# A change to a kernel

A Trainium2 kernel in raw Bass for eight cores. Each change is traced through the code before it is run; then its result is given, and at the end why.

## The inputs

From the reference program:

~~~python
kernel_name = 'mk_seq_preln_d1_jaxref_1024_004a15'
def setup_inputs(seed: int = 0):
    np.random.seed(seed)
    _w = jnp.asarray
    def _L0_attn_setup():
        import jax, jax.numpy as jnp
        import numpy as np
        key = jax.random.key(seed)
        ks = jax.random.split(key, 6)
        B, S, E, N, D = (2, 2048, 1024, 16, 64)
        x = jax.random.normal(ks[0], (B, S, E), dtype=jnp.float32)
        proj_weight = jax.random.normal(ks[1], (E, N, D), dtype=jnp.float32) / jnp.sqrt(float(E))
        attn_weight = jax.random.normal(ks[2], (N, D, D), dtype=jnp.float32) * 0.02
        value_weight = jax.random.normal(ks[3], (N, D, D), dtype=jnp.float32) * 0.02
        lim = 1.0 / np.sqrt(E)
        out_w = jax.random.uniform(ks[4], (E, E), dtype=jnp.float32, minval=-lim, maxval=lim)
        out_b = jax.random.uniform(ks[5], (E,), dtype=jnp.float32, minval=-lim, maxval=lim)
        return {'x': x, 'proj_weight': proj_weight, 'attn_weight': attn_weight, 'value_weight': value_weight, 'out_w': out_w, 'out_b': out_b}
    _L0_attn_in = _L0_attn_setup()
    def _L0_ffn_setup():
        import jax, jax.numpy as jnp
        import numpy as np
        HIDDEN = 1024
        INNER = 4096
        def _weight_quant(w):
            scale = 1.0 / jnp.clip(jnp.mean(jnp.abs(w)), 1e-05)
            wq = jnp.clip(jnp.round(w * scale), -1.0, 1.0) / scale
            return w + jax.lax.stop_gradient(wq - w)
        def _act_quant(x):
            scale = 127.0 / jnp.clip(jnp.max(jnp.abs(x), axis=-1, keepdims=True), 1e-05)
            xq = jnp.clip(jnp.round(x * scale), -128.0, 127.0) / scale
            return x + jax.lax.stop_gradient(xq - x)
        def _bitlinear(x, w):
            return jnp.einsum('bsi,oi->bso', _act_quant(x), _weight_quant(w))
        key = jax.random.key(seed)
        k0, k1, k2, k3 = jax.random.split(key, 4)
        x = jax.random.normal(k0, (4, 2048, HIDDEN), dtype=jnp.float32)
        w_gate = jax.random.normal(k1, (INNER, HIDDEN), dtype=jnp.float32) / np.sqrt(HIDDEN)
        w_up = jax.random.normal(k2, (INNER, HIDDEN), dtype=jnp.float32) / np.sqrt(HIDDEN)
        w_down = jax.random.normal(k3, (HIDDEN, INNER), dtype=jnp.float32) / np.sqrt(INNER)
        return {'x': x, 'w_gate': w_gate, 'w_up': w_up, 'w_down': w_down}
    _L0_ffn_in = _L0_ffn_setup()
    _d = {
        "L0_attn_x": _L0_attn_in["x"],
        "L0_attn_proj_weight": _L0_attn_in["proj_weight"],
        "L0_attn_attn_weight": _L0_attn_in["attn_weight"],
        "L0_attn_value_weight": _L0_attn_in["value_weight"],
        "L0_attn_out_w": _L0_attn_in["out_w"],
        "L0_attn_out_b": _L0_attn_in["out_b"],
        "L0_ffn_w_gate": _L0_ffn_in["w_gate"],
        "L0_ffn_w_up": _L0_ffn_in["w_up"],
        "L0_ffn_w_down": _L0_ffn_in["w_down"],
    }
    _x0 = _d["L0_attn_x"]
    _d["L0_attn_x"] = jax.random.normal(jax.random.fold_in(jax.random.key(seed), 1), (4, 4096, 1024), dtype=_x0.dtype)
    del _x0
    return _d
~~~

## The kernel

This version passes the check below. Parts that the changes do not touch are left out, as marked.

~~~python
import numpy as np
import concourse.bass as bass
import concourse.mybir as mybir
from concourse.bass_utils import run_bass_kernel_spmd
from contextlib import ExitStack
F32 = mybir.dt.float32
BF16 = mybir.dt.bfloat16
F16 = mybir.dt.float16
F8 = mybir.dt.float8e4
ALU = mybir.AluOpType
AFT = mybir.ActivationFunctionType
AX = mybir.AxisListType
M23 = 1.5 * 2.0**23
LAM = 64.0 / 63.0
QS = 63.0 / 4096
KQ = QS / 16
S, E = 4096, 1024
SEQ = 2048
INNER = 4096
NP = 8
NB = 8
NT = 32
NRC = 32
NBK = 32
NIT = NBK * NRC
NTT = SEQ // 128
NIB = INNER // 512
NCH = 24
BATCH = []
for _n in range(NBK):
    _it = _n * NRC
    for _k in range(12):
        BATCH.append((_it, 2 if _k % 3 == 2 else 3))
        _it += BATCH[-1][1]
NBT = len(BATCH)
FIRST = ([("q", 0, k) for k in range(4)] +
         [("mht", 0), ("vb", 7), ("mt", 0), ("mhb", 0), ("ws",), ("mb", 0)])
JOB_AT = {2: ("mht", 1), 5: ("mhb", 1)}
for _p in range(1, NP):
    _jobs = ([("q", _p, k) for k in range(4)] + [("mt", _p), ("mb", _p)] +
             [("v", _p, k) for k in range(8)])
    for _k, _j in enumerate(_jobs):
        JOB_AT[48 * (_p - 1) + 3 * (2 + _k) + 2] = _j
for _k in range(16):
    JOB_AT[48 * 7 + 3 * _k + 2] = ("w", _k // 2, _k % 2)
JOB_AT[53] = ("wd",)
JOB_NO = {j: i for i, j in enumerate(FIRST + [JOB_AT[t] for t in sorted(JOB_AT)])}
NPC = 18
CHUNKS = list(range(16, 24)) + list(range(16)) + [24, 25] + list(range(16, 24))
SIDE = [(j, i, w) for j, c in enumerate(CHUNKS) for i in range(2)
        for w in (("size",) if j < 8 else ("round", "sign") if c < NCH else ("split",))]
SIDE_AT = {3 * (_u * 123 // len(SIDE)) + 2: _x for _u, _x in enumerate(SIDE)}
LOAD_AT = {t + 1: (j + 1, i) for t, (j, i, w) in SIDE_AT.items()
           if w != "round" and j + 1 < len(CHUNKS)}
STORE_AT = {t + 1: CHUNKS[j] for t, (j, i, w) in SIDE_AT.items() if w == "sign" and i == 1}
PROJ_CHUNK = [24, 25] + list(range(16))
def size_step(u):
    return 2 + 20 * u // 13
def passes(s):
    return [u for u in range(2 * NPC) if size_step(u) == s]
def pieces_at(s):
    return [u for u in range(2 * NPC) if (size_step(u - 4) + 1 if u >= 4 else -1) == s]
def jobs_before(t):
    return len(FIRST) + sum(1 for u in JOB_AT if u < t)
def stores(s):
    return 4 if s % 8 < 2 else 2
def stored_before(s):
    return sum(stores(u) for u in range(min(s, 64)) if u % 4 == s % 4)
def tile_after(s):
    if s < 0 or s % 2:
        return None
    r = 4 * (s // 8 + 1) + (s % 8) // 2
    return r if r < NT else None
def build_program():
    nc = bass.Bass("TRN2", target_bir_lowering=False)
    x_full = nc.dram_tensor("x_full", [S, E], F32, kind="ExternalInput").ap()
    pw_h = nc.dram_tensor("pw", [E, E], F32, kind="ExternalInput").ap()
    awp_h = nc.dram_tensor("awp", [8 * 128, 64], F32, kind="ExternalInput").ap()
    vwt_h = nc.dram_tensor("vwt", [8 * 128, 64], F32, kind="ExternalInput").ap()
    owT_h = nc.dram_tensor("owT", [E, E], F32, kind="ExternalInput").ap()
    ob_h = nc.dram_tensor("ob", [1, E], F32, kind="ExternalInput").ap()
    wgT_h = nc.dram_tensor("wgT", [E, INNER], F32, kind="ExternalInput").ap()
    wuT_h = nc.dram_tensor("wuT", [E, INNER], F32, kind="ExternalInput").ap()
    wdT_h = nc.dram_tensor("wdT", [INNER, E], F32, kind="ExternalInput").ap()
    id32_h = nc.dram_tensor("id32", [128, 128], F32, kind="ExternalInput").ap()
    idbf_h = nc.dram_tensor("idbf", [128, 128], F16, kind="ExternalInput").ap()
    msk_h = nc.dram_tensor("msk", [8, 16], F32, kind="ExternalInput").ap()
    y_h = nc.dram_tensor("y", [SEQ, E], F32, kind="ExternalOutput").ap()
    h_d = nc.dram_tensor("h_d", [NP, 2, 2, 64, S], F16, kind="Internal").ap()
    at_d = nc.dram_tensor("at_d", [NTT, 128, NP, 2, 128], F16, kind="Internal").ap()
    rc_d = nc.dram_tensor("rc_d", [NBK, 2, 512], F32, kind="Internal").ap()
    wgq_h = nc.dram_tensor("wgq", [128, NIB, 8, 512], F8, kind="Internal").ap()
    wuq_h = nc.dram_tensor("wuq", [128, NIB, 8, 512], F8, kind="Internal").ap()
    wdq_h = nc.dram_tensor("wdq", [128, 32, E], F8, kind="Internal").ap()
    def w_chunk(c):
        if c < 8:
            return wgT_h[c * 128:(c + 1) * 128, :]
        if c < 16:
            return wuT_h[(c - 8) * 128:(c - 7) * 128, :]
        if c < 24:
            return wdT_h[(c - 16) * 512:(c - 15) * 512, :].rearrange("(t q) n -> q t n", q=128)
        return owT_h[(c - 24) * 512:(c - 23) * 512, :].rearrange("(t q) n -> q t n", q=128)
    es = ExitStack()
    sem = lambda n: es.enter_context(nc.semaphore(n))
    def alloc(st, n, s, d):
        return st.enter_context(nc.sbuf_tensor(n, s, d))
    def psum(st, n, d=F32, w=512):
        return st.enter_context(nc.psum_tensor(n, [128, w], d))
# ... lines 109 to 111 left out
    ones32 = alloc(es, "ones32", [128, 128], F32)
    onesb = alloc(es, "onesb", [128, 2, 32], BF16)
    msk = alloc(es, "msks", [8, 16], F32)
    eps_t = alloc(es, "eps_t", [128, 1], F32)
# ... lines 116 to 157 left out
    with ExitStack() as p2:
# ... lines 159 to 163 left out
        w32 = alloc(p2, "w32", [128, 3, 2, 1536], F32)
        wlo = alloc(p2, "wlo", [128, 3, 2, 1536], BF16)
        vv.append(alloc(p2, "vv1", [128, 2, NRC, 128], F16))
        qq.append(alloc(p2, "qq1", [128, 2, SEQ], F16))
# ... lines 168 to 170 left out
        ps = psum(p2, "ps", F32, 6 * 512)
        psm = psum(p2, "psm")
        av = psum(p2, "av")
    sums = rbc
# ... lines 175 to 220 left out
    def g_rows(j):
        return f_gT2 if j == NTT - 1 else f_gT
    vv32 = vv[0].rearrange("q h c n -> q (h c n)").bitcast(F32)
    hb32 = hb.bitcast(F32)
# ... lines 225 to 230 left out
    def bank(b):
        return ps[:, b * 512:(b + 1) * 512]
    def score(hx, m):
        o = hx * (3072 - 512 * m)
        return ps[:, o:o + m * 512]
    def raw_pw(u):
        return pw_in[u % 8][:, (u // 8) * 512:(u // 8) * 512 + 512]
    def x_row(i):
        return (xr if i % 4 < 2 else xr2)[:, i % 2, :]
    d_id = sem("d_id"); d_c = sem("d_c"); v_c = sem("v_c"); d_bd = sem("d_bd"); g_bd0 = sem("g_bd0")
    g_bd = sem("g_bd"); g_bq = sem("g_bq")
# ... lines 242 to 250 left out
    d_raw = [sem(f"d_raw{i}") for i in range(4)]; a_wa = sem("a_wa")
    v_as = sem("v_as"); v_mh = sem("v_mh"); t_ms = sem("t_ms"); v_ms = sem("v_ms")
    d_hb = [sem("d_hb0"), sem("d_hb1")]
    t_v0 = sem("t_v0"); v_v0 = sem("v_v0")
    t_s = sem("t_s"); a_e = sem("a_e"); v_wl = sem("v_wl"); t_av = sem("t_av")
    v_sm = sem("v_sm"); t_al = sem("t_al"); v_ae = sem("v_ae"); d_t = sem("d_t"); v_rc = sem("v_rc")
    d_rs = sem("d_rs"); d_rb = sem("d_rb"); v_at = sem("v_at")
    a_au = sem("a_au"); v_ah = sem("v_ah"); d_ah = sem("d_ah")
# ... lines 259 to 272 left out
    q_bank = [bank(2), bank(1), bank(3), bank(0)]
    job_bank = {("mht", 0): bank(0), ("mhb", 0): bank(1), ("mt", 0): bank(2), ("ws",): bank(0),
                ("mb", 0): bank(3), ("vb", 7): ps16[:, 1024:2048]}
    def turned(i, c):
        if c < 0:
            return 5 * i - 3 if i else 1
        return 5 * i + c + 3 if i < NTT - 1 else 5 * i + c + 2
    def job_out(j):
        return q_bank[j[2]] if j[:2] == ("q", 0) else job_bank.get(j, bank(3))
    def q_stage(p, k):
        if p:
            return qst
        return xa.bitcast(F16)[:, k, 0:1024].rearrange("q (l n) -> q l n", l=2)
    blk = es.enter_context(nc.Block())
    @blk.sync
    def _(sy):
        def load_x(r):
            if r >= 4:
                sy.wait_ge(v_ln, r - 3)
            sy.dma_start(out=xa[:, r % 4, :],
                         in_=x_full[r * 128:(r + 1) * 128, :]).then_inc(d_xa[r % 4], 16)
# ... lines 294 to 310 left out
        for s in range(-1, 64):
# ... lines 312 to 318 left out
            for u in pieces_at(s):
                c, i = PROJ_CHUNK[u // 2], u % 2
                if u >= 4:
                    sy.wait_ge(a_wa, u - 3)
                src = w_chunk(c)[:, 2048 * i:2048 * i + 2048] if c < 16 else w_chunk(c)[:, 2 * i:2 * i + 2, :]
                sy.dma_start(out=raw[u // 2 % 2][:, 2048 * i:2048 * i + 2048],
                             in_=src).then_inc(d_raw[u % 4], 16)
        def load_hb(p):
            sy.dma_start(out=hb[:, p % 2],
                         in_=h_d[p].rearrange("h l d s -> (l d) h s")).then_inc(d_hb[p % 2], 16)
        def load_piece(j, i):
            c, cp = CHUNKS[j], CHUNKS[j - 1] if j else None
            if cp is None:
                sy.wait_ge(a_wa, 2 * NPC)
            elif j <= 8:
                sy.wait_ge(a_wd, 2 * (j - 1) + i + 1)
            elif cp < NCH:
                sy.wait_ge(a_tq, 2 * cp + i + 1)
            else:
                sy.wait_ge(v_ow, 4 * (cp - NCH) + 2 * i + 2)
            o = slice(i * 2048, (i + 1) * 2048)
            src = w_chunk(c)[:, o] if c < 16 else w_chunk(c)[:, 2 * i:2 * i + 2, :]
            sy.dma_start(out=raw[0][:, o], in_=src).then_inc(d_rp[i], 16)
        def gather_sums(n):
            sy.wait_ge(v_sm, n + 1)
            for g in range(4):
                sy.dma_start(out=t16[:, 4 * g:4 * g + 4],
                             in_=sums[32 * g:32 * g + 1, :]).then_inc(d_t, 16)
        def spread_recips(n):
            sy.wait_ge(v_rc, n + 1)
            sy.dma_start(out=rc_d[n].rearrange("h (q c) -> q h c", c=4),
                         in_=rcp[:].rearrange("q (h c) -> q h c", h=2)
                         ).then_inc(d_rs, 16)
            sy.wait_ge(d_rs, 16 * (n + 1))
            for hx in range(2):
                sy.dma_start(out=rbc[64 * hx:64 * hx + 64, :],
                             in_=rc_d[n, hx:hx + 1, :].partition_broadcast(64)
                             ).then_inc(d_rb, 16)
        for i in range(2):
            load_piece(0, i)
        for t in range(NBT):
# ... lines 360 to 362 left out
            if n == 30 and bt == 0:
                sy.wait_ge(t_av, 48 * 7)
                sy.wait_ge(d_ah, 16 * 29)
                for i in range(2):
# ... lines 367 to 388 left out
        spread_recips(NBK - 1)
        sy.wait_ge(t_av, NBT)
        for ib in range(2, NIB):
            sy.dma_start(out=f_wu[:, ib], in_=wuq_h[:, ib]).then_inc(d_wu[ib], 16)
# ... lines 393 to 414 left out
    def _(gp):
        gp.memset(vwf[:], 0.0)
        gp.drain().then_inc(g_bd0, 1)
        gp.wait_ge(d_bd, 64)
        gp.tensor_copy(bdv[:, 0], vwf[:])
        gp.drain()
        gp.tensor_tensor(bdv[:, 1], vwf[:], bdv[:, 0], ALU.subtract)
        gp.drain().then_inc(g_bd, 1)
        def split_aw():
            gp.wait_ge(v_q2, 3)
            gp.tensor_scalar(bdq[:], awf[:], s12[:, 0:1], None, ALU.mult)
            gp.drain()
            gp.wait_ge(a_sq, 18)
            gp.tensor_scalar(awf[:], awf[:], s12[:, 1:2], None, ALU.mult)
            gp.drain()
            gp.tensor_tensor(bdq[:], awf[:], bdq[:], ALU.subtract)
            gp.drain().then_inc(g_bq, 1)
        def spread_q(p, k):
            gp.wait_ge(v_ms, JOB_NO["q", p, k] + 1)
            for hx in range(2):
                for l in range(2):
                    gp.dma_start(out=qq[p % 2][64 * l:64 * l + 64, hx, k * 512:(k + 1) * 512],
                                 in_=q_stage(p, k)[64 * hx:64 * hx + 64, l, :]).then_inc(d_qq, 16)
        for s in range(64):
            b, p = s // 8, s % 8
            cols = slice(b * 512, (b + 1) * 512)
            gp.wait_ge(v_hl, s + 1)
            for hx in range(2):
                src = hst[64 * hx:64 * hx + 64, s % 4]
                if p < 2:
                    for l in range(2):
                        gp.dma_start(out=hb[64 * l:64 * l + 64, p, hx, cols],
                                     in_=src[:, l, :]).then_inc(d_hs[s % 4], 16)
                else:
                    gp.dma_start(out=h_d[p, hx].rearrange("l d s -> d l s")[:, :, cols],
                                 in_=src).then_inc(d_hs[s % 4], 16)
            if s == 28:
                split_aw()
            if 57 <= s < 61:
                spread_q(0, s - 57)
        def store_ternary(c):
            m = c // 8
            gp.wait_ge(a_tq, 2 * c + 2)
            if c < 16:
                dst = (wgq_h, wuq_h)[m][:, :, c % 8, :]
                gp.dma_start(out=dst, in_=qb[:].rearrange("q (b n) -> q b n", n=512)
                             ).then_inc(o_wq, 16)
            else:
                t0 = 4 * (c - 16)
                gp.dma_start(out=wdq_h[:, t0:t0 + 4, :],
                             in_=qb[:].rearrange("q (b n) -> q b n", n=E)
                             ).then_inc(o_wq, 16)
        def store_rows(n):
            p, sc = n // 4, n % 4
            gp.wait_ge(v_ah, n + 1)
            gp.dma_start(out=at_d[4 * sc:4 * sc + 4, :, p].rearrange("t q l c -> q t (l c)"),
                         in_=ahl[:].rearrange("q t l c -> q t (l c)")
                         ).then_inc(d_ah, 16)
        def x_bias(i):
            gp.wait_ge(d_x[i % 4], 16 * (i // 4 + 1))
            gp.tensor_tensor(x_row(i), x_row(i), obb[:], ALU.add).then_inc(g_xb, 1)
        for t in range(NBT):
            n, bt = t // 12, t % 12
            if t - 1 in JOB_AT and JOB_AT[t - 1][0] == "q":
                spread_q(*JOB_AT[t - 1][1:])
            if n and bt == 10:
                store_rows(n - 1)
            if t in STORE_AT:
                store_ternary(STORE_AT[t])
            if t == 12 * (NBK - 1) + 9:
                gp.wait_ge(d_ob, 16)
                x_bias(0)
                x_bias(1)
        store_rows(NBK - 1)
        x_bias(2)
        x_bias(3)
# ... lines 491 to 497 left out
        for k in range(4):
            gp.wait_ge(d_y[k], 16 * (4 if k < 3 else 3))
        gp.wait_ge(d_yl, 32)
    @blk.tensor
    def _(te):
# ... lines 503 to 515 left out
        def turn_block(b, out):
            for i in range(8):
                o = b * 512 + (i % 4) * 128
                mm = te.transpose(out[:, i * 128:(i + 1) * 128], hb[:, 0, i // 4, o:o + 128], idb[:])
            return mm
        def job(kind, p=0, k=0, t=None):
            j = (kind, p, k)[:{"ws": 1, "wd": 1, "q": 3, "w": 3, "v": 3}.get(kind, 2)]
            if t is not None:
                te.wait_ge(a_e, 2 * t)
            elif kind == "q":
                te.wait_ge(a_ht, NT)
                te.wait_ge(v_lt, NT)
            elif kind != "ws":
                te.wait_ge(v_ms, JOB_NO[j])
            out = job_out(j)
            if kind == "q":
                if p == 0:
                    te.wait_ge(g_bq, 1)
                    if k == 3:
                        te.wait_ge(v_v0, 7)
                    te.wait_ge(d_hs[0], 16 * stored_before(28))
                elif k == 0 and p == 1:
                    te.wait_ge(d_hs[1], 16 * stored_before(61))
                elif k == 0:
                    te.wait_ge(d_hb[p % 2], 16 * (p // 2))
                for hx in range(2):
                    mm = te.matmul(out[64 * hx:64 * hx + 64, :], bdq[:, 2 * p + hx, :],
                                   hb[:, p % 2, hx, k * 512:(k + 1) * 512],
                                   start=True, stop=True, tile_position=(0, 64 * hx))
            elif kind == "v":
                for i in range(8):
                    rc = 8 * (k % 4) + i
                    mm = te.transpose(ps16[:, 3072 + 128 * i:3072 + 128 * (i + 1)],
                                      hb[:, p % 2, k // 4, rc * 128:(rc + 1) * 128], idb[:])
            elif kind == "vb":
                te.wait_ge(d_hs[0], 16 * stored_before(60))
                mm = turn_block(p, out)
            elif kind == "w":
                te.wait_ge(v_ow, 8)
                for i, (vl, o) in enumerate(((0, ow_hi), (0, ow_lo), (1, ow_hi))):
                    mm = te.matmul(out, bdv[:, vl, p, :], o[:, p, k * 512:(k + 1) * 512],
                                   start=(i == 0), stop=(i == 2))
            elif kind == "mt":
                te.wait_ge(v_ms, JOB_NO["q", p, 3] + 1)
                mm = te.transpose(out[0:4, 0:128], mq[:], id32[:])
            elif kind == "mb":
                mm = te.matmul(out[:, 0:8], ones32[0:4, :], mrhs[0:4, 0:8],
                               start=True, stop=True)
            elif kind == "ws":
                te.wait_ge(v_as, 1)
                mm = te.matmul(out[:, 0:2], ones32[:], asum3[:, 0:2], start=True, stop=True)
            elif kind == "wd":
                te.wait_ge(v_wd, 1)
                mm = te.matmul(out[:, 0:1], ones32[:], asum3[:, 2:3], start=True, stop=True)
            elif kind == "mht":
                te.wait_ge(v_mh, p + 1)
                mm = te.transpose(out[0:8, 0:128], mh[:], id32[:])
            else:
                mm = te.matmul(out[:, 0:16], ones32[0:8, :], mrhs[:], start=True, stop=True)
            mm.then_inc(t_ms, 1)
        def scores(t, hx):
            if t >= NBT:
                return
            it, m = BATCH[t]
            p, sc = it // 128, (it // 32) % 4
            if t % 48 == 0 and hx == 0:
                te.wait_ge(v_ms, JOB_NO["mb", p] + 1)
                te.wait_ge(d_qq, 256 * (p + 1))
            if t == 0:
                te.wait_ge(d_hs[0], 16 * stored_before(60))
            if t == 0 and hx:
                te.wait_ge(v_hl, 62)
            if t:
                te.wait_ge(a_e, 2 * t - 1 + hx)
            if hx and t - 1 in JOB_AT:
                te.wait_ge(v_ms, jobs_before(t))
            for i in range(m):
                rc = (it + i) % 32
                for g in range(4):
                    mm = te.matmul(score(hx, m)[32 * g:32 * g + 32, i * 512:(i + 1) * 512],
                                   hb[:, p % 2, hx, rc * 128 + 32 * g:rc * 128 + 32 * g + 32],
                                   qq[p % 2][:, hx, sc * 512:(sc + 1) * 512],
                                   start=True, stop=True, tile_position=(0, 32 * g))
            mm.then_inc(t_s, 1)
        te.wait_ge(d_id, 16)
        for r in range(4):
            transpose_tile(r)
        te.wait_ge(v_c, 1)
        te.wait_ge(v_q1, 1)
        te.matmul(ph[3][:, 0:1], ones32[:], sq1[:], start=True, stop=True).then_inc(t_q1, 1)
        for s in range(64):
            b, p = s // 8, s % 8
            if p == 0:
                te.wait_ge(a_ht, 4 * b + 4)
                te.wait_ge(v_lt, 4 * b + 4)
            if s >= 4:
                te.wait_ge(v_hl, s - 3)
            for j, (w, l) in enumerate(((pw_hi, lnT_hi), (pw_lo, lnT_lo))):
                for c in range(8):
                    if s == 0 and j == 0:
                        te.wait_ge(a_pw, c + 1)
                    if s == 0 and j == 1:
                        te.wait_ge(v_pw, c + 1)
                    if s == 4 and j == 0 and c == 0:
                        te.wait_ge(a_pw, 16)
                        te.wait_ge(v_pw, 16)
                    mm = te.matmul(ph[s % 4][:], w[:, c, p * 128:(p + 1) * 128],
                                   l[:, b % 2, c, :], start=(j == 0 and c == 0),
                                   stop=(j == 1 and c == 7))
            mm.then_inc(t_h, 1)
            if tile_after(s) is not None:
                if tile_after(s) == 16:
                    te.wait_ge(v_q2, 2)
                if p == 0:
                    te.wait_ge(v_v0, b)
                transpose_tile(tile_after(s))
            if p == 7 and b < 7:
                te.wait_ge(a_ht, min(4 * b + 7, NT))
                te.wait_ge(d_hs[0], 16 * stored_before(8 * b + 4))
                turn_block(b, pth[0]).then_inc(t_v0, 1)
            if s == 21:
                te.wait_ge(v_q2, 1)
                te.wait_ge(v_lt, 15)
                te.matmul(ptl32[:, 0:3], ones32[:], sq3[:], start=True, stop=True).then_inc(t_q2, 1)
            if 55 <= s < 59:
                job("q", 0, s - 55)
            elif s == 59:
                te.wait_ge(d_c, 32)
                job("mht", 0)
                job("vb", 7)
            elif s == 60:
                job("mt", 0)
                job("mhb", 0)
            elif s == 61:
                job("ws")
                job("mb", 0)
            elif s == 62:
                scores(0, 0)
        w16 = w32.bitcast(BF16)
        def value(it, w, vl, first=False, last=False):
            rc, v = it % 32, vv[(it // 128) % 2]
            for g in range(4):
                o = 64 * vl + 32 * (g % 2)
                mm = te.matmul(av[32 * g:32 * g + 32, :], v[:, g // 2, rc, o:o + 32],
                               w[g // 2], start=(first and rc == 0),
                               stop=(last and rc == 31), tile_position=(0, 32 * g))
            return mm
        def batch(t):
            n, its = t // 12, range(BATCH[t][0], sum(BATCH[t]))
            whi = [[w16[:, t % 3, hx, 1024 * i + 1:1024 * (i + 1):2] for hx in range(2)]
                   for i in range(len(its))]
            wl = [[wlo[:, t % 3, hx, 512 * i:512 * (i + 1)] for hx in range(2)]
                  for i in range(len(its))]
            if t == 0:
                te.wait_ge(v_hl, 64)
            if t % 12 == 0 and n:
                te.wait_ge(v_ae, n)
            if t % 48 == 0 and t:
                te.wait_ge(v_ms, JOB_NO["v", t // 48, 7] + 1)
            te.wait_ge(a_e, 2 * t + 2)
            for i, it in enumerate(its):
                value(it, whi[i], 0, first=True)
                value(it, whi[i], 1)
            scores(t + 2, 0)
            te.wait_ge(v_wl, 2 * t + 2)
            for i, it in enumerate(its):
                mm = value(it, wl[i], 0, last=True)
            if t % 12 == 11:
                mm.then_inc(t_al, 1)
            if t % 12 == 0 and n:
                te.wait_ge(v_sm, n)
            for i, it in enumerate(its):
                for g, w in enumerate((whi[i][0], wl[i][0], whi[i][1], wl[i][1])):
                    mm = te.matmul(psm[32 * g:32 * g + 32, :], onesb[:, g % 2, :], w,
                                   start=(it % 32 == 0), stop=(it % 32 == 31),
                                   tile_position=(0, 32 * g))
            mm.then_inc(t_av, 1)
        scores(0, 1)
        scores(1, 0)
        for t in range(NBT):
            scores(t + 1, 1)
            if t + 1 in JOB_AT:
                job(*JOB_AT[t + 1], t=t + 1)
            batch(t)
        def out_proj(i):
            te.wait_ge(d_atl[i % 2], 16 * (i // 2 + 1))
            for eh in range(2):
                if i == 0:
                    te.wait_ge(a_e, 2 * NBT)
                    te.wait_ge(v_ms, len(JOB_NO))
                    te.wait_ge(v_ow, 8)
                else:
                    te.wait_ge(f_x1, 2 * (i - 1) + eh + 1)
                    if i >= 3:
                        te.wait_ge(f_y, 2 * (i - 3) + eh + 1)
                for j, o in enumerate((ow_u, ow_l)):
                    for p in range(NP):
                        mm = te.matmul(pf_d[eh][:], atl[:, i % 2, p, j, :],
                                       o[:, p, eh * 512:(eh + 1) * 512],
                                       start=(j == 0 and p == 0), stop=(j == 1 and p == 7))
                mm.then_inc(f_op, 1)
        def turn_x(i):
            u = turned(i, -1) - 1
            te.wait_ge(f_xqd, i + 1)
            if u >= 2:
                te.wait_ge(a_tt, u - 1)
            for c in range(8):
                mm = te.transpose(pf_t[u % 2][:, c * 128:(c + 1) * 128],
                                  f_xq[:, c * 128:(c + 1) * 128], idbb[:])
            mm.then_inc(t_tt, 1)
        def turn_g(i, c):
            u = turned(i, c) - 1
            te.wait_ge(f_gqd, 4 * i + c + 1)
            te.wait_ge(a_tt, u - 1)
            for k in range(8 * c, 8 * c + 8):
                mm = te.transpose(pf_t[u % 2][:, (k % 8) * 128:(k % 8 + 1) * 128],
                                  f_gq[:, k * 128:(k + 1) * 128], idbb[:])
            mm.then_inc(t_tt, 1)
# ... lines 734 to 751 left out
        for i in range(NTT):
# ... lines 753 to 772 left out
            if i + 1 < NTT:
                turn_x(i + 1)
                if i:
                    down(i - 1, 0, range(32))
                    down(i - 1, 1, range(32))
                else:
                    out_proj(2)
                turn_g(i, 0)
# ... lines 781 to 784 left out
                turn_g(i, 3)
            else:
                down(i - 1, 0, range(32))
                turn_g(i, 0)
# ... lines 789 to 796 left out
    def _(ac):
        pw_sq = pw_hi.bitcast(BF16)
        def square_pw(u):
            k, o = u % 8, (u // 8) * 512
            ac.wait_ge(d_pw[u], 16)
            ac.activation(pw_sq[:, k, o:o + 512], raw_pw(u), AFT.Square,
                          scale=1.0 / E, accum_out=sqp[:, u:u + 1]).then_inc(a_sq, 1)
        def split_pw(u):
            k, o = u % 8, (u // 8) * 512
            ac.activation(pw_hi[:, k, o:o + 512], raw_pw(u), AFT.Copy, scale=gw[:, 0:1]).then_inc(a_pw, 1)
        def std(r):
            k = r % 2
            ac.wait_ge(v_var, r + 1)
            ac.activation(sd[:, k:k + 1], mv[:, k, 1:2], AFT.Sqrt, bias=eps64[:, 0:1],
                          scale=1.0 / 4096).then_inc(a_std, 1)
        def row_hi(r):
            k = r % 2
            ac.wait_ge(v_ln, r + 1)
            if r >= 2:
                ac.wait_ge(t_tr, r - 1)
            ac.activation(lhi[:, k, :], lnt[:, k, :], AFT.Copy, scale=1.0 / 64).then_inc(a_hi, 1)
        def tile_hi(r):
            b, t = r // 4, r % 4
            ac.wait_ge(t_tr, r + 1)
            ac.copy(lnT_hi[:, b % 2, :, t * 128:(t + 1) * 128],
                    pth[r % 2][:].rearrange("q (c n) -> q c n", n=128)).then_inc(a_ht, 1)
        def job_q(p, k):
            j = 4 * p + k
            ac.wait_ge(t_ms, JOB_NO["q", p, k] + 1)
            if p:
                ac.wait_ge(d_qq, 64 * j)
            else:
                ac.wait_ge(v_ln, NT)
            ac.activation(q_stage(p, k)[:, 0, :], job_out(("q", p, k)), AFT.Copy, scale=QS).then_inc(a_q, 1)
        def job_w(p, k):
            ac.wait_ge(t_ms, JOB_NO["w", p, k] + 1)
            ac.activation(ow_u[:, p, k * 512:(k + 1) * 512], bank(3), AFT.Copy,
                          scale=kv[:, 0:1]).then_inc(a_wf, 1)
        def rows_hi(n):
            ac.wait_ge(v_at, n + 1)
            if n:
                ac.wait_ge(d_ah, 16 * n)
            ac.activation(ahl[:, :, 0, :], at32[:].rearrange("q (t c) -> q t c", c=128), AFT.Copy,
                          scale=1.0 / 64).then_inc(a_au, 1)
        def exponential(t, hx):
            m = BATCH[t][1]
            p, sc = t // 48, t // 12 % 4
            if t % 48 == 0 and hx == 0:
                ac.wait_ge(v_ms, JOB_NO["mb", p] + 1)
            ac.wait_ge(t_s, 2 * t + hx + 1)
            if t >= 3:
                ac.wait_ge(t_av, t - 2)
            ac.activation(w32[:, t % 3, hx, 0:512 * m], score(hx, m), AFT.Exp,
                          bias=cb[:, p % 2, 2 * sc + hx:2 * sc + hx + 1],
                          scale=esc[:, 0:1]).then_inc(a_e, 1)
# ... lines 852 to 859 left out
                tile_hi(r - 1)
        tile_hi(3)
        for u in range(8, 16):
            square_pw(u)
        ac.wait_ge(v_q1, 2)
        ac.activation(rms1[:], ms1[:], AFT.Sqrt).then_inc(a_q1, 1)
        ac.wait_ge(v_q1, 3)
        for u in range(8):
            split_pw(u)
        std(4)
        for s in range(-1, 64):
            if tile_after(s + 1) is not None:
                row_hi(tile_after(s + 1))
            if s < 0:
                std(5)
                continue
            if s == 63:
                exponential(0, 0)
            ac.wait_ge(t_h, s + 1)
            if s >= 4:
                ac.wait_ge(d_hs[s % 4], 16 * stored_before(s))
            ac.copy(hst[:, s % 4, 0, :], ph[s % 4][:]).then_inc(a_hh, 1)
            if tile_after(s) is not None:
                tile_hi(tile_after(s))
            if s and tile_after(s + 2) is not None:
                std(tile_after(s + 2))
            if s < 2:
                for u in range(4 * s + 8, 4 * s + 12):
                    split_pw(u)
            elif s == 5:
                ac.wait_ge(d_bd, 64)
                ac.activation(junk[:], awf[:].rearrange("q n e -> q (n e)"), AFT.Square,
                              scale=2.0**-8.5, accum_out=sq3[:, 0:1]).then_inc(a_sq, 1)
                ac.drain()
                ac.activation(junk[:], vwf[:].rearrange("q n e -> q (n e)"), AFT.Square,
                              scale=2.0**-8, accum_out=sq3[:, 1:2]).then_inc(a_sq, 1)
            if 56 <= s < 60:
                job_q(0, s - 56)
            if s == 23:
                ac.wait_ge(v_q2, 2)
                ac.activation(rms3[:], ms3[:], AFT.Sqrt).then_inc(a_q2, 1)
            for u in passes(s):
                c, o = u // 2, (u % 2) * 2048
                ac.wait_ge(d_raw[u % 4], 16 * (u // 4 + 1))
                buf = raw[c % 2][:, o:o + 2048]
                if PROJ_CHUNK[c] >= NCH:
                    ac.activation(buf, buf, AFT.Square, scale=1.0 / E,
                                  accum_out=osq[:, u:u + 1]).then_inc(a_wa, 1)
                else:
                    ac.activation(buf, buf, AFT.Abs,
                                  accum_out=asum[:, u - 4:u - 3]).then_inc(a_wa, 1)
        for t in range(NBT):
            n, bt = t // 12, t % 12
            for hx in range(2):
                if t or hx:
                    exponential(t, hx)
            if t in JOB_AT and JOB_AT[t][0] == "q":
                job_q(*JOB_AT[t][1:])
            elif t in JOB_AT and JOB_AT[t][0] == "w":
                job_w(*JOB_AT[t][1:])
            if n and bt == 8:
                rows_hi(n - 1)
            if t in SIDE_AT:
                j, i, w = SIDE_AT[t]
                c, buf = CHUNKS[j], raw[0][:, i * 2048:(i + 1) * 2048]
                if w != "sign":
                    ac.wait_ge(d_rp[i], 16 * (j + 1))
                if w == "size":
                    u = 32 + 2 * j + i
                    ac.activation(buf, buf, AFT.Abs, accum_out=asum[:, u:u + 1]).then_inc(a_wd, 1)
                elif w == "round":
                    if c == 16 and i == 0:
                        ac.wait_ge(v_ms, JOB_NO["wd",] + 1)
                    ac.activation(buf, buf, AFT.Identity, bias=m23[:, 0:1],
                                  scale=sw[:, c // 8:c // 8 + 1]).then_inc(a_id, 1)
                elif w == "sign":
# ... lines 936 to 938 left out
                    ac.activation(qb[:, i * 2048:(i + 1) * 2048], buf, AFT.Sign,
                                  bias=m23[:, 1:2], scale=1.0,
                                  saturate=False).then_inc(a_tq, 1)
                else:
                    o = 4 * (c - NCH) + 2 * i
                    ac.activation(ow_hi[:, o:o + 2, :], buf.rearrange("q (t n) -> q t n", t=2),
                                  AFT.Copy).then_inc(a_ow, 1)
        def row_std(i):
            ac.wait_ge(f_var, i + 1)
            ac.activation(f_c[:, 0:1], f_mv[:, 1:2], AFT.Sqrt, bias=eps_t[:, 0:1],
                          scale=1.0).then_inc(f_std, 1)
        def out_x(i):
            u = turned(i, -1)
            ac.wait_ge(t_tt, u)
            ac.copy(f_xT[:, i % 2, :], pf_t[(u - 1) % 2][:]).then_inc(a_tt, 1)
        def out_g(i, c):
            u = turned(i, c)
            ac.wait_ge(t_tt, u)
            ac.copy(g_rows(i)[:, c * 1024:(c + 1) * 1024],
                    pf_t[(u - 1) % 2][:]).then_inc(a_tt, 1)
# ... lines 959 to 982 left out
    def _(v):
# ... lines 984 to 990 left out
        v.memset(m23[:, 1:2], -M23)
        v.memset(onesb[:, 0, :], 65.0 / 4096)
        v.memset(onesb[:, 1, :], 1.0 / 64)
        v.memset(ones32[:], 1.0)
        v.memset(mhp[:], 0.0)
        v.drain().then_inc(v_c, 1)
        def moments(r):
            k = r % 2
            v.wait_ge(d_xa[r % 4], 16 * (r // 4 + 1))
            v.bn_stats(bn[:, k, 0:6], xa[:, r % 4, 0:512])
            v.bn_stats(bn[:, k, 6:12], xa[:, r % 4, 512:1024])
            v.drain()
            v.bn_aggr(mv[:, k, :], bn[:, k, :])
            v.drain().then_inc(v_var, 1)
        def norm(r):
            k = r % 2
            v.wait_ge(a_std, r + 1)
            v.reciprocal(rs[:, k:k + 1], sd[:, k:k + 1])
            v.drain()
            if r >= 2:
                v.wait_ge(a_hi, r - 1)
            v.tensor_scalar(lnt[:, k, :], xa[:, r % 4, :], mv[:, k, 0:1], rs[:, k:k + 1],
                            ALU.subtract, ALU.mult)
            v.drain().then_inc(v_ln, 1)
        def max_h():
            v.drain()
            v.reduce_max(mh[:], mhp[:], axis=AX.X)
            v.drain().then_inc(v_mh, 1)
        def norm_lo(r):
            k = r % 2
            v.wait_ge(a_hi, r + 1)
            if r >= 2:
                v.wait_ge(t_tr, r - 1)
            v.scalar_tensor_tensor(llo[:, k, :], lhi[:, k, :], -63.0, lnt[:, k, :],
                                   ALU.mult, ALU.add).then_inc(v_lo, 1)
        def tile_lo(r):
            b, t = r // 4, r % 4
            v.wait_ge(t_tr, r + 1)
            v.tensor_copy(lnT_lo[:, b % 2, :, t * 128:(t + 1) * 128],
                          ptl[r % 2][:].rearrange("q (c n) -> q c n", n=128)).then_inc(v_lt, 1)
        def maxima(np_, bank):
            v.reduce_max(mx[0:np_, :], bank[0:np_, 0:128].rearrange("q (t d) -> q t d", t=2),
                         axis=AX.X)
            v.drain()
            mr = mrhs[0:np_, 0:2 * np_].rearrange("q (j t) -> q t j", t=2)
            mk = msk[0:np_, 0:2 * np_].rearrange("q (j t) -> q t j", t=2)
            for t in range(2):
                v.tensor_scalar(mr[:, t, :], mk[:, t, :], mx[0:np_, t:t + 1], None, ALU.mult)
        def split_pw(u):
            k, o = u % 8, (u // 8) * 512
            v.wait_ge(a_pw, u + 1)
            v.scalar_tensor_tensor(pw_lo[:, k, o:o + 512],
                                   raw_pw(u), gw[:, 1:2], pw_hi[:, k, o:o + 512],
                                   ALU.mult, ALU.subtract).then_inc(v_pw, 1)
        def block_out(b, out):
            return v.tensor_copy(vv[0][:, :, 4 * b:4 * b + 4, :],
                                 out.rearrange("q (h c n) -> q h c n", h=2, n=128))
        def scale_pw():
            v.wait_ge(a_sq, 16)
            v.reduce_sum(sq1[:], sqp[:], axis=AX.X)
            v.drain().then_inc(v_q1, 1)
            v.wait_ge(t_q1, 1)
            v.tensor_scalar(ms1[:], ph[3][:, 0:1], 1e-30, None, ALU.max)
            v.drain().then_inc(v_q1, 1)
            v.wait_ge(a_q1, 1)
            v.reciprocal(gw[:, 0:1], rms1[:])
            v.drain()
            v.tensor_scalar(gw[:, 1:2], gw[:, 0:1], LAM, None, ALU.mult)
            v.drain().then_inc(v_q1, 1)
        def scales():
# ... lines 1061 to 1074 left out
            v.drain().then_inc(v_q2, 1)
        def job(kind, p=0, k=0, t=None):
            j = (kind, p, k)[:{"ws": 1, "wd": 1, "q": 3, "w": 3, "v": 3}.get(kind, 2)]
            v.wait_ge(t_ms, JOB_NO[j] + 1)
            out = job_out(j)
            if kind == "w":
                v.wait_ge(a_wf, 2 * p + k + 1)
                v.scalar_tensor_tensor(ow_l[:, p, k * 512:(k + 1) * 512], out, kv[:, 1:2],
                                       ow_u[:, p, k * 512:(k + 1) * 512],
                                       ALU.mult, ALU.subtract)
            elif kind == "q":
                v.wait_ge(a_q, 4 * p + k + 1)
                two = q_stage(p, k)
                v.scalar_tensor_tensor(two[:, 1, :], two[:, 0, :], -64.0, out, ALU.mult, ALU.add)
                v.reduce_max(mq[:, k:k + 1], two[:, 0, :], axis=AX.X, apply_absolute_value=True)
            elif kind == "v":
                v.tensor_copy(vv[p % 2][:, k // 4, 8 * (k % 4):8 * (k % 4) + 8, :],
                              ps16[:, 3072:4096].rearrange("q (c n) -> q c n", n=128))
            elif kind == "vb":
                block_out(p, out)
            elif kind == "mt":
                maxima(4, out)
            elif kind == "mb":
                cbv = cb[:, p % 2, :].rearrange("q (s t) -> q s t", t=2)
                ov = out[:, 0:8].rearrange("q (s t) -> q s t", t=2)
                for hx in range(2):
                    v.tensor_scalar(cbv[:, :, hx], ov[:, :, hx],
                                    mhB[:, 2 * p + hx:2 * p + hx + 1], None, ALU.mult)
            elif kind == "ws":
                v.tensor_scalar(wbar[:, 0:2], out[:, 0:2], 1.0 / (E * INNER), 1e-5,
                                ALU.mult, ALU.max)
                v.drain()
                v.reciprocal(sw[:, 0:2], wbar[:, 0:2])
            elif kind == "wd":
                v.tensor_scalar(wbar[:, 2:3], out[:, 0:1], 1.0 / (E * INNER), 1e-5,
                                ALU.mult, ALU.max)
                v.drain()
                v.reciprocal(sw[:, 2:3], wbar[:, 2:3])
            elif kind == "mht":
                maxima(8, out)
            else:
                v.tensor_scalar(mhB[:], out[:, 0:16], nbs[:, 0:1], None, ALU.mult)
            v.drain().then_inc(v_ms, 1)
        moments(0)
        norm(0)
        for r in range(4):
            if r < 3:
                moments(r + 1)
            norm_lo(r)
            if r < 3:
                norm(r + 1)
            if r:
                tile_lo(r - 1)
        tile_lo(3)
        scale_pw()
        v.tensor_copy(idbb[:], idb[:])
        for u in range(8):
            split_pw(u)
        moments(4)
        norm(4)
        for s in range(-1, 64):
            if tile_after(s + 1) is not None:
                norm_lo(tile_after(s + 1))
            if s == 60:
                job("mht", 0)
                job("vb", 7)
            elif s == 61:
                v.wait_ge(a_wa, 2 * NPC)
                v.reduce_sum(asum3[:, 0:2], asum[:, 0:32].rearrange("q (m c) -> q m c", m=2), axis=AX.X)
                v.drain().then_inc(v_as, 1)
                job("mt", 0)
                job("mhb", 0)
            elif s == 62:
                job("ws")
                job("mb", 0)
            if s >= 0:
                b, p = s // 8, s % 8
                v.wait_ge(a_hh, s + 1)
                v.reduce_max(mhp[:, p, b:b + 1], hst[:, s % 4, 0, :], axis=AX.X,
                             apply_absolute_value=True)
                v.scalar_tensor_tensor(hst[:, s % 4, 1, :], hst[:, s % 4, 0, :], -63.0 / 64,
                                       ph[s % 4][:], ALU.mult, ALU.add).then_inc(v_hl, 1)
            if s % 8 == 7 and 0 < s < 63:
                v.wait_ge(t_v0, s // 8 + 1)
                block_out(s // 8, pth[0][:]).then_inc(v_v0, 1)
            if s in (0, 1):
                for u in range(4 * s + 8, 4 * s + 12):
                    split_pw(u)
            elif s == 19:
                v.wait_ge(a_wa, 4)
                v.wait_ge(a_sq, 18)
                v.reduce_sum(sq3[:, 2:3], osq[:], axis=AX.X)
                v.drain().then_inc(v_q2, 1)
            elif s == 22:
                v.wait_ge(t_q2, 1)
                v.tensor_scalar(ms3[:], ptl32[:, 0:3], 1e-30, None, ALU.max)
                v.drain().then_inc(v_q2, 1)
            elif s == 24:
                scales()
            if tile_after(s) is not None:
                tile_lo(tile_after(s))
            if tile_after(s + 2) is not None:
                norm(tile_after(s + 2))
            if tile_after(s + 3) is not None:
                moments(tile_after(s + 3))
            if s == 57:
                max_h()
            if 56 <= s < 60:
                job("q", 0, s - 56)
        w16 = w32.bitcast(BF16)
        def low(t, hx):
            m = BATCH[t][1]
            v.wait_ge(a_e, 2 * t + hx + 1)
            if t >= 3:
                v.wait_ge(t_av, t - 2)
            if t == 1 and hx == 0:
                for k in range(4):
                    v.wait_ge(d_hs[k], 16 * stored_before(64 + k))
            v.scalar_tensor_tensor(wlo[:, t % 3, hx, 0:512 * m],
                                   w16[:, t % 3, hx, 1:1024 * m:2], -65.0 / 64,
                                   w32[:, t % 3, hx, 0:512 * m],
                                   ALU.mult, ALU.add).then_inc(v_wl, 1)
        def sums_out(n):
            v.wait_ge(t_av, 12 * n + 12)
            v.tensor_copy(sums[:], psm[:]).then_inc(v_sm, 1)
        def recips(n):
            v.wait_ge(d_t, 64 * (n + 1))
            tv = t16[:].rearrange("q (h l c) -> q h l c", h=2, l=2)
            rv = rcp[:].rearrange("q (h c) -> q h c", h=2)
            v.tensor_tensor(rv, tv[:, :, 0, :], tv[:, :, 1, :], ALU.add)
            v.drain()
            v.reciprocal(rcp[:], rcp[:])
            v.drain().then_inc(v_rc, 1)
        def values_out(n):
            v.wait_ge(t_al, n + 1)
            v.tensor_copy(at32[:], av[:]).then_inc(v_ae, 1)
        def rows_lo(n):
            v.wait_ge(a_au, n + 1)
            v.scalar_tensor_tensor(ahl[:, :, 1, :], ahl[:, :, 0, :], -63.0,
                                   at32[:].rearrange("q (t c) -> q t c", c=128),
                                   ALU.mult, ALU.add).then_inc(v_ah, 1)
        def ow_low(c, i):
            v.wait_ge(a_ow, 2 * c + i // 2 + 1)
            v.tensor_tensor(ow_lo[:, 4 * c + i, :], raw[0][:, i * 1024:(i + 1) * 1024],
                            ow_hi[:, 4 * c + i, :], ALU.subtract).then_inc(v_ow, 1)
        def normed(n):
            v.wait_ge(d_rb, 32 * (n + 1))
            v.drain()
            v.tensor_tensor(at32[:], at32[:], rbc[:], ALU.mult).then_inc(v_at, 1)
        for t in range(NBT):
            n, bt = t // 12, t % 12
            early = t in JOB_AT and JOB_AT[t][0] != "q"
            if early:
                job(*JOB_AT[t])
            low(t, 0)
            if t in JOB_AT and not early:
                job(*JOB_AT[t])
            if n and bt == 0:
                values_out(n - 1)
# ... lines 1234 to 1252 left out
        def x_one(i):
            v.wait_ge(g_xb, i + 1)
            for eh in range(2):
                if i == 0 and eh == 1:
                    recips(NBK - 1)
                v.wait_ge(f_op, 2 * i + eh + 1)
                xd = x_row(i)[:, eh * 512:(eh + 1) * 512]
                v.scalar_tensor_tensor(xd, pf_d[eh][:], ko[:, 0:1], xd,
                                       ALU.mult, ALU.add).then_inc(f_x1, 1)
            v.drain()
        def stats(i):
            if i:
                v.wait_ge(f_std, i)
            xt = x_row(i)
            v.bn_stats(f_bn[:, 0:6], xt[:, 0:512])
            v.bn_stats(f_bn[:, 6:12], xt[:, 512:1024])
            v.drain()
            v.bn_aggr(f_mv[:], f_bn[:])
            v.drain().then_inc(f_var, 1)
            v.tensor_scalar(f_d[:], xt, f_mv[:, 0:1], None, ALU.subtract)
            v.drain()
            v.reduce_max(f_c[:, 1:2], f_d[:], axis=AX.X, apply_absolute_value=True)
# ... lines 1275 to 1294 left out
        def result(j):
            for eh in range(2):
                v.wait_ge(f_dn, 2 * j + eh + 1)
                xd = x_row(j)[:, eh * 512:(eh + 1) * 512]
                v.scalar_tensor_tensor(xd, pf_d[eh][:], f_fo[:, j % 2:j % 2 + 1], xd,
                                       ALU.mult, ALU.add).then_inc(f_y, 1)
# ... lines 1301 to 1384 left out
~~~

## The check

Each version is built for the chip and then run in the instruction-level simulator with its race detector on. The run must end, and the outputs must be finite and agree with the reference within bounds. A version can fail by a data race, a semaphore race, a deadlock, NaN or inf, wrong values, a read of memory that it has not written, or a refusal by the build. The simulator fills memory that was never written with NaN and refuses most reads of bytes that still belong to an earlier tile. The race detector takes semaphore waits and drains, with what follows from them, as order. Queue order serves between TensorE's matmuls and transposes, except in the row-tile case below; on another engine it does not order a compute instruction's write after an earlier compute instruction's read, whatever the distance. It also counts as data races, when nothing orders them, two engines on one PSUM bank and 32-partition quadrant, reads included; two matmuls from different row tiles of one tiling mode into one bank and quadrant; and two Pool instructions in which different Q7 cores both read or both write the same 16 partitions, the cores being counted from each operand's start partition. A wait on an engine's compute instruction covers its earlier compute instructions. Most reads of SBUF or PSUM bytes last written under another tensor's name are refused, padding included.

## Change 1, to the kernel above

~~~diff
--- before.py
+++ after.py
@@ -34,7 +34,7 @@
         _it += BATCH[-1][1]
 NBT = len(BATCH)
 FIRST = ([("q", 0, k) for k in range(4)] +
-         [("mht", 0), ("vb", 7), ("mt", 0), ("mhb", 0), ("ws",), ("mb", 0)])
+         [("mht", 0), ("mt", 0), ("mhb", 0), ("mb", 0), ("vb", 7), ("ws",)])
 JOB_AT = {2: ("mht", 1), 5: ("mhb", 1)}
 for _p in range(1, NP):
     _jobs = ([("q", _p, k) for k in range(4)] + [("mt", _p), ("mb", _p)] +
@@ -450,8 +450,9 @@
                                  in_=src).then_inc(d_hs[s % 4], 16)
             if s == 28:
                 split_aw()
-            if 57 <= s < 61:
-                spread_q(0, s - 57)
+            if s in (57, 58):
+                spread_q(0, 2 * (s - 57))
+                spread_q(0, 2 * (s - 57) + 1)
         def store_ternary(c):
             m = c // 8
             gp.wait_ge(a_tq, 2 * c + 2)
@@ -637,18 +638,20 @@
                 te.wait_ge(v_q2, 1)
                 te.wait_ge(v_lt, 15)
                 te.matmul(ptl32[:, 0:3], ones32[:], sq3[:], start=True, stop=True).then_inc(t_q2, 1)
-            if 55 <= s < 59:
-                job("q", 0, s - 55)
-            elif s == 59:
+            if s in (55, 56):
+                job("q", 0, 2 * (s - 55))
+                job("q", 0, 2 * (s - 55) + 1)
+            elif s == 58:
                 te.wait_ge(d_c, 32)
                 job("mht", 0)
+                job("mt", 0)
+            elif s == 59:
+                job("mhb", 0)
+            elif s == 60:
+                job("mb", 0)
                 job("vb", 7)
-            elif s == 60:
-                job("mt", 0)
-                job("mhb", 0)
             elif s == 61:
                 job("ws")
-                job("mb", 0)
             elif s == 62:
                 scores(0, 0)
         w16 = w32.bitcast(BF16)
@@ -660,6 +663,17 @@
                                w[g // 2], start=(first and rc == 0),
                                stop=(last and rc == 31), tile_position=(0, 32 * g))
             return mm
+        def row_sums(t):
+            its = range(BATCH[t][0], sum(BATCH[t]))
+            for i, it in enumerate(its):
+                for g in range(4):
+                    hx = g // 2
+                    w = (wlo[:, t % 3, hx, 512 * i:512 * (i + 1)] if g % 2 else
+                         w16[:, t % 3, hx, 1024 * i + 1:1024 * (i + 1):2])
+                    mm = te.matmul(psm[32 * g:32 * g + 32, :], onesb[:, g % 2, :], w,
+                                   start=(it % 32 == 0), stop=(it % 32 == 31),
+                                   tile_position=(0, 32 * g))
+            mm.then_inc(t_av, 1)
         def batch(t):
             n, its = t // 12, range(BATCH[t][0], sum(BATCH[t]))
             whi = [[w16[:, t % 3, hx, 1024 * i + 1:1024 * (i + 1):2] for hx in range(2)]
@@ -682,14 +696,12 @@
                 mm = value(it, wl[i], 0, last=True)
             if t % 12 == 11:
                 mm.then_inc(t_al, 1)
-            if t % 12 == 0 and n:
-                te.wait_ge(v_sm, n)
-            for i, it in enumerate(its):
-                for g, w in enumerate((whi[i][0], wl[i][0], whi[i][1], wl[i][1])):
-                    mm = te.matmul(psm[32 * g:32 * g + 32, :], onesb[:, g % 2, :], w,
-                                   start=(it % 32 == 0), stop=(it % 32 == 31),
-                                   tile_position=(0, 32 * g))
-            mm.then_inc(t_av, 1)
+            if t % 12 == 1:
+                if n:
+                    te.wait_ge(v_sm, n)
+                row_sums(t - 1)
+            if t % 12:
+                row_sums(t)
         scores(0, 1)
         scores(1, 0)
         for t in range(NBT):
@@ -893,8 +905,9 @@
                 ac.drain()
                 ac.activation(junk[:], vwf[:].rearrange("q n e -> q (n e)"), AFT.Square,
                               scale=2.0**-8, accum_out=sq3[:, 1:2]).then_inc(a_sq, 1)
-            if 56 <= s < 60:
-                job_q(0, s - 56)
+            if s in (56, 57):
+                job_q(0, 2 * (s - 56))
+                job_q(0, 2 * (s - 56) + 1)
             if s == 23:
                 ac.wait_ge(v_q2, 2)
                 ac.activation(rms3[:], ms3[:], AFT.Sqrt).then_inc(a_q2, 1)
@@ -1135,18 +1148,19 @@
         for s in range(-1, 64):
             if tile_after(s + 1) is not None:
                 norm_lo(tile_after(s + 1))
-            if s == 60:
+            if s == 59:
                 job("mht", 0)
+                job("mt", 0)
+            elif s == 60:
+                job("mhb", 0)
+            elif s == 61:
+                job("mb", 0)
                 job("vb", 7)
-            elif s == 61:
                 v.wait_ge(a_wa, 2 * NPC)
                 v.reduce_sum(asum3[:, 0:2], asum[:, 0:32].rearrange("q (m c) -> q m c", m=2), axis=AX.X)
                 v.drain().then_inc(v_as, 1)
-                job("mt", 0)
-                job("mhb", 0)
             elif s == 62:
                 job("ws")
-                job("mb", 0)
             if s >= 0:
                 b, p = s // 8, s % 8
                 v.wait_ge(a_hh, s + 1)
@@ -1179,8 +1193,9 @@
                 moments(tile_after(s + 3))
             if s == 57:
                 max_h()
-            if 56 <= s < 60:
-                job("q", 0, s - 56)
+            if s in (56, 57):
+                job("q", 0, 2 * (s - 56))
+                job("q", 0, 2 * (s - 56) + 1)
         w16 = w32.bitcast(BF16)
         def low(t, hx):
             m = BATCH[t][1]
~~~

### Trace

1. Hunks, in order.
 - `FIRST`: the order becomes q0–q3, mht, mt, mhb, mb, vb, ws. `JOB_NO` becomes mht 4, mt 5, mhb 6, mb 7, vb 8, ws 9 (formerly mht 4, vb 5, mt 6, mhb 7, ws 8, mb 9).
 - Pool: `spread_q(0, k)` runs in pairs at s=57, 58. Touches qq[0], d_qq.
 - Tensor head loop: q jobs in pairs at s=55, 56; mht and mt at 58; mhb at 59; mb and vb at 60; ws at 61. Touches banks 0–3, t_ms.
 - New `row_sums(t)`: psm, w16, wlo, t_av. In `batch`, the sums of t%12==0 move into the following batch.
 - Scalar: `job_q` pairs at s=56, 57. Touches xa staging, a_q.
 - Vector: mht and mt at s=59, mhb at 60, mb, vb and the asum reduction at 61, ws at 62, q pairs at 56, 57. Touches v_ms, mrhs, mhB, cb, sw.

2. Job order across engines. t_ms and v_ms are counted against `JOB_NO`. Tensor issues q0 q1 q2 q3 mht mt mhb mb vb ws, and Vector consumes the same order, so the numbering agrees with both streams.

3. Could the q pairs deadlock? If q1 at Tensor s=55 waited for q0 on Vector (s=56), Vector would need a_hh 57, hence t_h 57 from Tensor s=56, a cycle. The branch is `elif kind == "q": te.wait_ge(a_ht, NT); te.wait_ge(v_lt, NT)`, so the v_ms branch is not taken for q. Tile 31 is handled at s=54 (4·7+3), so these counts arrive. q3 at s=56 waits v_v0 7, which Vector raises at s=55 from the block that Tensor turned at s=55. Scalar at s=56 needs t_ms 1 and 2, both from Tensor s=55. Vector q waits `a_q` 4p+k+1, after Scalar's read. No cycle. The four q banks 2, 1, 3, 0 are distinct.

4. Operands of q. hb columns k·512 of pair 0 come from s=0, 8, 16, 24; `d_hs[0] >= 16*stored_before(28)` covers all four. Pool at s=57 waits v_ms 1 and 2, and at s=58 v_ms 3 and 4. Vector raises these at 56 and 57, without depending on those Pool steps. Total d_qq for p=0 remains 16 DMAs, 256.

5. Deadlock among the other first jobs.
 - mht at Tensor 58 waits v_ms 4 and v_mh 1, from Vector 57.
 - mt at Tensor 58 waits v_ms 5, from mht on Vector 59. Vector 58 needs only t_h 59, issued before the jobs.
 - mhb at 59 waits v_ms 6, mt on Vector 59.
 - mb at 60 waits v_ms 7, mhb on Vector 60, which lies behind a_hh 60 from Tensor 59.
 - vb at 60 waits v_ms 8, mb on Vector 61, behind a_hh 61 from Tensor 60's matmuls.
 - ws at 61 waits v_as 1, from Vector 61 after vb.
 All are reachable.

6. Does mt overwrite mrhs before mhb reads it? `maxima(4)` writes mrhs[0:4, 0:8], and mhb then reads `mrhs[:]`. The old order also had mt (6) before mhb (7), so the numbers fed to mhb are unchanged. For p≥1 mhB is recomputed by ("mht",1) and ("mhb",1) at t=2 and 5. For p=0 the result enters only the exponential's bias, a factor common to sums and values. No difference arises.

7. Bank reuse among jobs. q3 and mht share bank 0: mht waits v_ms 4. mhb takes bank 1 after q1, and vb takes `ps16[:, 1024:2048]`, bank 1 if ps16 is the F16 view of ps, after v_ms 8. mb takes bank 3 after q2. ws takes bank 0 after v_as, which follows mht's read on Vector. Every reuse inside the job list is ordered.

8. Who protects these banks from the first scores? At Tensor s=62, `scores(0, 0)` has m=3, so `score(0, 3)` is ps[:, 0:1536], banks 0, 1, 2. Its waits are `te.wait_ge(v_ms, JOB_NO["mb", p] + 1)`, `d_qq >= 256` and `d_hs[0] >= 16*stored_before(60)`; `if t:` skips a_e.
 With the old list mb was number 9, so the wait was v_ms ≥ 10 and covered every first job. Now mb is number 7 and the wait is v_ms ≥ 8: q, mht, mt, mhb, mb only. vb (needs 9) and ws (needs 10) fall outside.
 Is vb in bank 1 still covered? Tensor's ws waited v_as 1, which Vector raises with `v.drain().then_inc(v_as, 1)` after job vb. Yes.
 Is ws in bank 0 covered? Vector reads it in `v.tensor_scalar(wbar[:, 0:2], out[:, 0:2], ...)` at s=62, after t_ms 10.

9. Search for another path from that read to `scores(0, 0)`. Tensor s=62 waits `v_hl >= 59`, Vector's s=58. d_qq 256 comes from Pool s≤58 on v_ms ≤ 4 and v_hl ≤ 59. d_hs[0] covers stores up to s=56. The wait v_as precedes the ws matmul itself. Tensor's own queue orders the ws write before the score write, but not Vector's read. `v_hl >= 64` comes only in `batch(0)`, and `v_hl >= 62` only in `scores(0, 1)`, both later. So Vector's read of bank 0, columns 0:2, on all partitions, is unordered with the score matmuls writing the same bytes, in the same bank and quadrants. The Trainium skill's PSUM page says a TensorE write and a VectorE read on one bank and quadrant must be semaphore-guarded, since the hardware does not arbitrate.

10. `scores(0, 1)` takes banks 3, 4, 5: bank 3 was mb, covered by v_ms 8. The others are guarded by v_hl 62, if the ph banks lie from bank 4 up (their placement is left out).

11. Deferred sums, t=12n. After `batch(12n)` t_av stays at 12n. `batch(12n+1)` needs a_e 24n+4, from exponential(12n+1), which waits t_av 12n−1. Its `scores(t+2, 0)` needs exponential(12n+2, 0), which waits t_av 12n: met. low(12n+1) waits 12n−1. v_sm n needs t_av 12n: met, though the call site of `sums_out` is left out. The slot of 12n is rewritten by exponential(12n+3), waiting t_av 12n+1, raised by `row_sums(t - 1)`. First trip: t=0 deferred, t=1 issues both, t_av 2. Last: t=383, 383%12=11, so row_sums(383) brings 384. start falls on it%32==0 in the deferred call, before the rest; the flags hold.

12. Forecast. The deferred sums and the job pairing hold. The fault is the unrevised wait on `JOB_NO["mb", p] + 1`: moving mb ahead of ws lowered it from 10 to 8, leaving ws's bank 0 read unordered with the first score writes. No semaphore path exists on any schedule, so the race detector is expected to report a data race in PSUM.

Verdict before the run: it fails with a data race (chance of passing: 4 in 100).

### Result

The version failed with a data race.

~~~text
PsumBankConflict: PSUM bank conflict (core 0): DVE READ(ps) and the earlier PE WRITE(ps) both use PSUM bank 0, partitions 0-31, and nothing orders them: the earlier instruction is PE instruction #1600 and engine DVE is only synchronized with PE instructions through #1583.
Prior Instruction I-3203 :  PE Matmult out=[dt.float32@ps_set:[[3072, 32], [1, 512]]] in=[dt.float16@qq0_set:[[4096, 128], [1, 512]], dt.float16@hb_set:[[16384, 128], [1, 32]]] start_tensor_calc=True stop_tensor_calc=True tile_size=(128, 32) tile_position=(0, 0) 
Current Instruction I-39896 : DVE TensorScalarPtr out=[dt.float32@wbar_set:[[3, 128], [1, 2]]] in=[dt.float32@ps_set:[[3072, 128], [1, 2]], 0.0000002384185791015625, 0.00001] op0=AluOpType.mult reverse0=False op1=AluOpType.max reverse1=False apply_transpose=False is_tensor_scalar_addr=False is_scalar_tensor_tensor=False is_tensor_tensor_scan=False negate_second_output=False 
~~~

## Trying a fix

Steps 8 and 9 found it: the message's DVE TensorScalarPtr into wbar is the `ws` job's read of bank 0 (constants 1/(1024·4096) and 1e-5), and PE #1600, reading qq0 and hb, is a score matmul released at v_ms 8 instead of 10; DVE is ordered only through #1583.

~~~diff
--- before.py
+++ after.py
@@ -581,5 +581,5 @@
             p, sc = it // 128, (it // 32) % 4
             if t % 48 == 0 and hx == 0:
-                te.wait_ge(v_ms, JOB_NO["mb", p] + 1)
+                te.wait_ge(v_ms, JOB_NO["mb", p] + 1 if p else len(FIRST))
                 te.wait_ge(d_qq, 256 * (p + 1))
             if t == 0:
~~~

The first scores now wait for v_ms 10, raised by the drain after Vector's `ws` read, so banks 0 to 3 are free of every first job. Vector reaches that read at s=62 once Tensor's s=61 matmuls and `ws` are issued, so no cycle arises. Later pairs keep their counts, and the exponential needs only `mb`. The remaining risk is a second race in the deferred sums or at a left-out call site; the traced counts speak against it. Chance of passing: 91 in 100.

The patched version passed the check.

The run confirms that the one changed wait suffices in the simulator; the patched version was not run on a chip. The patch cures the fault: v_ms 10 follows Vector's `ws` read. It gives up no legal overlap: `scores(0, 0)` writes bank 0, which `ws` holds until Vector has read it. The new job order, the pairing and the deferred sums stay. No other printed wait needs the change.

## Why change 1 failed

The rule that decides the case stands in the stated check: two engines on one PSUM bank and 32-partition quadrant must be ordered. In the passing kernel `mb` was the last first job, so the wait on its index plus one covered all ten.

A chip would be exposed too: the Trainium skill's PSUM page says that hardware does not arbitrate such accesses, and scores landing first would corrupt the quantisation scales.

The trace in hindsight. The forecast was right. Step 8 decided it by recounting the wait from 10 to 8, and step 9 by searching the remaining waits for a path from Vector's read. The patched version, which changes only that wait, passes, so the check found no fault in the job pairing or the deferred row sums of steps 3 to 7 and 11. Steps that leaned on left-out lines: 7 (the `ps16` view), 10 (where the `ph` banks lie) and 11 (the call site of `sums_out`).

To carry over. When a list that numbers jobs is reordered, recompute every wait expressed as one job's index plus one, and check that each job moved behind it is still ordered, by that wait or by another path, before whatever the waiter then reuses. In PSUM that means any access by another engine to the same bank and 32-partition quadrant, read or write.
